# A change to a kernel

A Trainium2 kernel in raw Bass. Each change is traced through the code before it is run; then its result is given, and at the end why.

## The inputs

From the reference program:

~~~python
kernel_name = 'mk_early_fusion_embed_d2_tok_img1024_r4_65f18f'
~~~

The reference program's inputs, by name, type and shape:

~~~text
x: float32 [8, 256, 64, 2]
x_txt: int32 [8, 77]
L0_tok_log_dt: float32 [256]
L0_tok_inv_A_real: float32 [256, 64]
L0_tok_A_imag: float32 [256, 64]
L0_tok_B_ri: float32 [256, 64, 2]
L0_txt_E0: float32 [5000, 256]
L0_txt_W0: float32 [256, 256]
L0_txt_E1: float32 [5000, 64]
L0_txt_W1: float32 [64, 256]
L0_txt_E2: float32 [40257, 64]
L0_txt_W2: float32 [64, 256]
L0_attn_Wq: float32 [256, 256]
L0_attn_bq: float32 [256]
L0_attn_Wk: float32 [256, 256]
L0_attn_bk: float32 [256]
L0_attn_Wv: float32 [256, 256]
L0_attn_bv: float32 [256]
L0_attn_Wo: float32 [256, 256]
L0_attn_bo: float32 [256]
L0_attn_ln_g: float32 [256]
L0_attn_ln_b: float32 [256]
L0_ffn_Wg: float32 [4, 256, 4]
L0_ffn_bg: float32 [4, 4]
L0_ffn_W1: float32 [4, 256, 1024]
L0_ffn_b1: float32 [4, 1024]
L0_ffn_W2: float32 [4, 1024, 256]
L0_ffn_b2: float32 [4, 256]
L1_attn_Wq: float32 [256, 256]
L1_attn_bq: float32 [256]
L1_attn_Wk: float32 [256, 256]
L1_attn_bk: float32 [256]
L1_attn_Wv: float32 [256, 256]
L1_attn_bv: float32 [256]
L1_attn_Wg: float32 [256, 256]
L1_attn_bg: float32 [256]
L1_attn_Wo: float32 [256, 256]
L1_attn_bo: float32 [256]
L1_attn_gamma: float32 [256]
L1_attn_beta: float32 [256]
L1_ffn_router_w: float32 [16, 256]
L1_ffn_gate_up_proj: float32 [16, 256, 512]
L1_ffn_down_proj: float32 [16, 256, 256]
L1_ffn_shared_gate_w: float32 [1024, 256]
L1_ffn_shared_up_w: float32 [1024, 256]
L1_ffn_shared_down_w: float32 [256, 1024]
~~~

## The kernel

This version passes the check below. Parts that the changes do not touch are left out, as marked.

~~~python
from contextlib import ExitStack, contextmanager
import concourse.bass as bass
from concourse import mybir
F32 = mybir.dt.float32
F32R = mybir.dt.float32r
I32 = mybir.dt.int32
U32 = mybir.dt.uint32
ALU = mybir.AluOpType
ACT = mybir.ActivationFunctionType
AX = mybir.AxisListType
ds = bass.ds
B, SSM_ROWS, TXT_ROWS, D = 8, 256, 77, 256
S = SSM_ROWS + TXT_ROWS
CHUNK = S // 3
NCH = S // CHUNK
NT = B * NCH
T = B * S
KC = D // 128
MODES = 64
NA, NB = 8, 32
# ... lines 21 to 27 left out
    def __init__(self, eng, sem, start=0):
        self.eng, self.sem, self.start, self.n = eng, sem, start, 0
# ... lines 30 to 59 left out
    def sem(name):
        sems.append(nc.alloc_semaphore(name=prefix + name))
        return sems[-1]
# ... lines 63 to 65 left out
def embed(nc, io, h, ident, ident_ready):
    with ExitStack() as ctx:
        def sb(name, shape, dt=F32):
            return ctx.enter_context(nc.sbuf_tensor(name, shape, dt))
        def sem(name):
            return ctx.enter_context(nc.semaphore(name))
# ... lines 72 to 79 left out
        w_hi = sb("w_hi", [128, 2, NA, D])
# ... lines 81 to 84 left out
        loaded, params = sem("ssm_loaded"), sem("ssm_params")
# ... lines 86 to 107 left out
        t_loaded, w_loaded, rows_known = sem("txt_loaded"), sem("txt_wloaded"), sem("txt_rows_known")
# ... lines 109 to 123 left out
        def _(sp):
# ... lines 125 to 133 left out
            sp.dma_start(ssm_x[:, 0], io["x"].rearrange("r n c h -> (r n) c h")).then_inc(loaded, 16)
            sp.dma_start(ssm_x[0:64, 1], io["x"][1]).then_inc(loaded, 16)
            sp.dma_start(ssm_x[64:128, 1], io["x"][0]).then_inc(loaded, 16)
            sp.dma_start(ident[:], io["ident"]).then_inc(ident_ready, 16)
            sp.dma_start(txt_w, io["W_txt"]).then_inc(w_loaded, 16)
# ... lines 139 to 143 left out
        def _(act):
            for b in range(B):
                act.wait_ge(t_turned, b + 1)
                nc.scalar.copy(emb_t[:, b % 2, :], turn_ps[:, b % 2, 0:KT * TXT_ROWS]).then_inc(copied, 1)
# ... lines 148 to 150 left out
                nc.scalar.copy(res[:, b % 2, :], out_ps[0:TXT_ROWS, b % 2, 0:D]).then_inc(res_ok, 1)
# ... lines 152 to 157 left out
            for n, (j, g) in enumerate(turns):
                if n % 2:
                    act.wait_ge(turned, n + 1)
                    nc.scalar.copy(row_out(j, g), row_in(n, j)).then_inc(kept_odd, 1)
        @block.vector
        def _(v):
# ... lines 164 to 250 left out
            v.wait_ge(loaded, 48)
# ... lines 252 to 256 left out
            for p in range(2):
                v.wait_ge(placed[p], B // 2 * 16)
# ... lines 259 to 283 left out
        def _(pe):
            pe.sem_inc(multiplied, 2)
            pe.wait_ge(ident_ready, 16)
            pe.wait_ge(w_loaded, 16)
# ... lines 288 to 345 left out
def row_stats(c, src, stats, mv, n=NT):
    v = c.eng
    with v.Fori(0, n) as t:
        v.bn_stats(stats[:, ds(t, 1), :].rearrange("p o s -> p (o s)"),
                   src[:, ds(t, 1), :].rearrange("p o d -> p (o d)")).then_inc(c.sem, 1)
# ... lines 351 to 378 left out
def normalise(nc, name, src, dst_t, ident, ident_ready, known_stats=None):
    with ExitStack() as ctx:
        def sb(what, shape, dt=F32):
            return ctx.enter_context(nc.sbuf_tensor(f"{name}_{what}", shape, dt))
        def sem(what):
            return ctx.enter_context(nc.semaphore(f"{name}_{what}"))
# ... lines 385 to 394 left out
        def _(v):
# ... lines 396 to 403 left out
            with v.Fori(0, NT // U) as i:
                for p in range(U):
                    t = i * U + p
                    v.wait_ge(turned, t + 1)
                    v.tensor_scalar(rows[:, p, :], src[:, ds(t, 1), :].rearrange("p o d -> p (o d)"),
                                    mv[:, ds(t, 1), 0], small[:, 2, ds(t, 1)],
                                    ALU.subtract, ALU.mult).then_inc(rows_ok, 1)
        @block.scalar
        def _(act):
# ... lines 413 to 415 left out
            with act.Fori(0, NT // U) as i:
                for p in range(U):
                    t = i * U + p
                    act.wait_ge(turned, t + 1 + U)
                    nc.scalar.copy(dst_t[:, :, ds(t * CHUNK, CHUNK)],
                                   ps[:, p, 0:KC * CHUNK].rearrange("p (k t) -> p k t", k=KC)).then_inc(copied, 1)
        @block.tensor
        def _(pe):
            pe.wait_ge(ident_ready, 16)
            pe.sem_inc(turned, U)
            with pe.Fori(0, NT // U) as i:
                for p in range(U):
                    t = i * U + p
                    pe.wait_ge(rows_ok, t + 1)
                    pe.wait_ge(copied, t + 1)
                    for k in range(KC):
# ... lines 432 to 443 stand in the diff
        w_k = sb("w_k", [128, KC, D])
        w_o = sb("w_o", [128, KC, D])
        b_qv = sb("b_qv", [CHUNK, 2 * D])
# ... lines 447 to 450 left out
        k_max = sb("k_max", [128, KC, B])
        k_sum = sb("k_sum", [128, KC, B])
        k_inv = sb("k_inv", [128, KC, B])
# ... lines 454 to 463 left out
        loaded, dve, x_copied, projected = sem("loaded"), sem("dve"), sem("x_copied"), sem("projected")
# ... lines 465 to 467 left out
        state_mult, state_ok, out_mult, out_ok = sem("state_mult"), sem("state_ok"), sem("out_mult"), sem("out_ok")
        var_ready, root_done, n_ok, n_turned = sem("var_ready"), sem("root_done"), sem("n_ok"), sem("n_turned")
        n_t_ok, o_mult, h_ok, bias_added = sem("n_t_ok"), sem("o_mult"), sem("h_ok"), sem("bias_added")
# ... lines 471 to 473 left out
        ps = ctx.enter_context(nc.psum_tensor("la_ps", [128, 8, 512], F32))
        block = ctx.enter_context(nc.Block())
# ... lines 476 to 480 left out
        def q_part(n):
            return heads(qv[:, TQ * n:TQ * n + TQ, 0:D])
        @block.sync
        def _(sp):
            sp.dma_start(w_qv[:], io["la_w_qv"]).then_inc(loaded, 16)
            sp.dma_start(w_k[:], io["la_w_k"]).then_inc(loaded, 16)
            sp.dma_start(w_o[:], io["la_w_o"]).then_inc(loaded, 16)
            sp.dma_start(b_qv[:], io["la_b_qv"].broadcast_to([CHUNK, 2 * D])).then_inc(loaded, 16)
            sp.dma_start(b_o[:], io["la_b_o"].broadcast_to([CHUNK, D])).then_inc(loaded, 16)
            sp.dma_start(cols[:], io["la_cols"]).then_inc(loaded, 16)
            sp.dma_start(head_mask[:], io["head_mask"]).then_inc(loaded, 16)
            sp.wait_ge(zero_ok, 1)
# ... lines 493 to 498 stand in the diff
            g.memset(zeros[:], 0.0).then_inc(zero_ok, 1)
            with g.Fori(0, NT // 2) as i:
                for p in range(2):
                    t = i * 2 + p
                    g.wait_ge(projected, t + 1)
                    g.tensor_copy(x_s[:, p], x_t[:, :, ds(t * CHUNK, CHUNK)]).then_inc(x_copied, 1)
            g.wait_ge(loaded, 16 * 7)
            g.tensor_tensor(h[:], h[:], b_o[:].unsqueeze(1).broadcast_to([CHUNK, NT, D]), ALU.add).then_inc(bias_added, 1)
        @block.tensor
        def _(pe):
            for s in (projected, k_turned, state_mult, q_turned, out_mult, n_turned, o_mult):
                pe.sem_inc(s, 2)
            pe.wait_ge(loaded, 16 * 7)
            pe.wait_ge(ident_ready, 16)
# ... lines 513 to 520 left out
            with pe.Fori(0, B) as b:
                for m in range(KC):
                    pe.wait_ge(k_ok, b * KC + m + 1)
                    for k in range(KC):
                        mm = pe.matmul(ps[:, 2 + m, 0:S], w_k[:, k, 128 * m:128 * m + 128],
                                       x_t[:, k, ds(b * S, S)], start=(k == 0), stop=(k == KC - 1))
                    mm.then_inc(k_mult, 1)
            pe.wait_ge(qv_ok, NT + 4)
            pe.wait_ge(k_ok, B * KC + 2)
# ... lines 530 to 544 left out
            def state_and_output(b):
# ... lines 546 to 553 left out
                for m in range(KC):
                    pe.wait_ge(state_ok, b * KC + m + 3)
                    pe.wait_ge(q_t_ok, b * KC + m + 3)
                    pe.wait_ge(out_ok, b * KC + m + 1)
# ... lines 558 to 575 left out
            def project_pair(i):
                for p in range(2):
                    t = i * 2 + p
                    pe.wait_ge(n_t_ok, t + 3)
                    pe.wait_ge(h_ok, t + 1)
# ... lines 581 to 590 left out
        def _(act):
            for s in (k_ok, q_t_ok, out_ok, n_t_ok):
                act.sem_inc(s, 2)
            act.wait_ge(loaded, 16 * 7)
# ... lines 595 to 609 left out
            def keep_q(b):
                for m in range(KC):
                    act.wait_ge(q_turned, b * KC + m + 3)
                    act.wait_ge(out_mult, b * KC + m + 1)
                    nc.scalar.copy(q_t[:, m].rearrange("p j t -> p (j t)"), ps[:, 2 + m, 0:S]).then_inc(q_t_ok, 1)
            def keep_out(b):
                for m in range(KC):
                    act.wait_ge(out_mult, b * KC + m + 3)
                    nc.scalar.copy(out[:, ds(b * NCH, NCH), 128 * m:128 * m + 128],
                                   ps[0:CHUNK, 6 + m, 0:NCH * 128].rearrange("p (j e) -> p j e", j=NCH)).then_inc(out_ok, 1)
# ... lines 620 to 638 left out
        def _(v):
# ... lines 640 to 642 left out
            v.wait_ge(loaded, 16 * 7)
            for n in range(NQ):
# ... lines 645 to 654 left out
                v.tensor_tensor(q_part(n), q_part(n), red.unsqueeze(3).broadcast_to([CHUNK, TQ, HEADS, DH]),
                                ALU.subtract).then_inc(q_sub, 1)
# ... lines 657 to 665 left out
            v.wait_ge(k_red, B)
# ... lines 667 to 695 left out
            v.wait_ge(out_ok, B * KC + 2)
# ... lines 697 to 701 left out
            def rows_pair(i):
                for p in range(2):
                    t = i * 2 + p
                    v.wait_ge(n_turned, t + 1)
                    v.tensor_scalar(q_rows[:, p, 0:KC, :].rearrange("p k e -> p (k e)"),
                                    out[:, ds(t, 1), :].rearrange("p o d -> p (o d)"),
                                    mv[:, ds(t, 1), 0], small[:, 2, ds(t, 1)],
                                    ALU.subtract, ALU.mult).then_inc(n_ok, 1)
            def add_pair(i):
                for p in range(2):
# ... lines 712 to 714 left out
                    v.tensor_tensor(row, row, ps[0:CHUNK, 2 + p, 0:D], ALU.add).then_inc(h_ok, 1)
            def stats_pair(i):
                for p in range(2):
                    t = i * 2 + p
                    v.wait_ge(h_ok, t + 3)
                    v.bn_stats(h_stats[:, ds(t, 1), :].rearrange("p o s -> p (o s)"),
# ... lines 721 to 728 left out
EXPERTS, ROUNDS, FF = 4, 4, 1024
FT = FF // 128
NG2 = 2
GT = NT // NG2
WIN = 128
NW = (2 * GT * CHUNK + EXPERTS * (WIN - 1)) // WIN
# ... lines 735 to 747 stand in the diff
        sem = ctx.enter_context(cleared_semaphores(nc, "mo_"))
        PHASES = NG2 * ROUNDS
        GU = 2
        RING = 2 * GU
        GB = GT // GU
        ROWS_AT = 4
# ... lines 754 to 760 stand in the diff
        g_hi, g_lo = sb("g_hi", [128, 2, HALF], F32R), sb("g_lo", [128, 2, HALF], F32R)
        y = sb("y", [WIN, 2, D])
        b1 = sb("b1", [WIN, EXPERTS, FF])
        b2 = sb("b2", [WIN, EXPERTS, D])
# ... lines 765 to 768 left out
        before = sb("before", [CHUNK, 2, EXPERTS, EXPERTS])
# ... lines 770 to 781 left out
        place = sb("place", [CHUNK, NG2, 2, GT], I32)
        weight = sb("weight", [CHUNK, NG2, 2, GT])
        win_expert = sb("win_expert", [CHUNK, 1 + NG2 * NW], I32)
        mv = sb("mv", [CHUNK, NT, 2])
        small = sb("small", [CHUNK, 4, NT])
        cmp = y_rows[:, 0:2].rearrange("p a b d -> p a (b d)")[:, :, 0:GT * EXPERTS * EXPERTS].rearrange(
            "p a (t e f) -> p a t e f", e=EXPERTS, f=EXPERTS)
        win_cmp = y_rows[:, 0, 0, 0:NW * EXPERTS].rearrange("p (g e) -> p g e", e=EXPERTS)
# ... lines 790 to 796 stand in the diff
                                                              sem("x_f_ok"), sem("gate_mult"))
        gate_dve, arg_ok, tanh_ok, hot_ok, counted, place_ok = (sem("gate_dve"), sem("arg_ok"), sem("tanh_ok"), sem("hot_ok"),
                                                                sem("counted"), sem("place_ok"))
        kept_added, stats_ok, last_gathered = sem("kept_added"), sem("stats_ok"), [sem(f"last_gathered{n}") for n in range(GB)]
# ... lines 801 to 804 left out
        x_turned, x_hi_ok, x_lo_ok, hid_mult = sem("x_turned"), sem("x_hi_ok"), sem("x_lo_ok"), sem("hid_mult")
        biased, gelu_ok, g_turned = sem("biased"), sem("gelu_ok"), sem("g_turned")
        hi_ok, lo_ok, y_mult, y_ok = sem("hi_ok"), sem("lo_ok"), sem("y_mult"), sem("y_ok")
# ... lines 808 to 814 stand in the diff
        def gate_slot(j):
            return ps[:, GA, j * KC * CHUNK:(j + 1) * KC * CHUNK]
        LG_AT, COUNT_AT, SUM_AT = 0, EXPERTS * GT, 2 * EXPERTS * GT
        def row_of(grp, t):
            return h[:, grp * GT + t, :]
        def is_at(n, at):
            return isinstance(n, int) and n == at
# ... lines 822 to 832 left out
        def _(sp):
            for dst, name in ((w_g, "mo_w_g"), (b_g, "mo_b_g"), (before, "before"), (early, "early"), (numbers, "mo_numbers"),
                              (keep, "mo_keep"), (fills, "mo_fills"), (b1, "mo_b1"), (b2, "mo_b2")):
# ... lines 836 to 847 stand in the diff
                sp.wait_ge(x_turned, q + 1)
                sp.dma_start(x[:, s, :], window(x_sorted, grp, w)).then_inc(x_loaded[s], 16)
            def store(s, q, grp, w):
                sp.wait_ge(y_ok, q + 3)
                sp.dma_start(window(y_sorted, grp, w), y[:, s, :]).then_inc(y_stored[s], 16)
# ... lines 853 to 871 left out
            for grp in range(NG2):
                sp.dma_start(kept(grp), h_dram[:, grp * GT:(grp + 1) * GT, :]).then_inc(kept_loaded[grp], 16)
        @block.gpsimd
        def _(gp):
# ... lines 876 to 879 left out
            def scatter(ex, grp):
                arrived((place_ok, ex + 1), (row_ok, ex * GT + GT))
                for t in range(GT):
                    for k in range(2):
                        gp.indirect_dma_start(x_sorted[grp], bass.IndirectOffsetOnAxis(ap=place[:, grp, k, t:t + 1].bitcast(U32), axis=0),
                                              row_of(grp, t), None).then_inc(scattered, 16)
            def gather(ex, grp):
                for t in range(GT):
# ... lines 888 to 892 left out
                    for k in range(2):
                        gp.indirect_dma_start(y_rows[:, t % RING, k, :], None, y_sorted[grp],
# ... lines 895 to 905 left out
            for t in range(GT):
                for k in range(2):
                    gp.indirect_dma_start(last_rows[:, t, k, :], None, y_sorted[1],
                                          bass.IndirectOffsetOnAxis(ap=place[:, 1, k, t:t + 1].bitcast(U32), axis=0)
                                          ).then_inc(last_gathered[t // GU], 16)
        @block.tensor
# ... lines 912 to 918 stand in the diff
                    t = b * GU + j
                    pe.wait_ge(row_ok, ex * GT + t + 1)
                    for k in range(KC):
                        mm = pe.transpose(gate_slot(j)[:, k * CHUNK:(k + 1) * CHUNK], row_of(grp, t)[:, 128 * k:128 * k + 128],
                                          ident[0:CHUNK, 0:CHUNK])
# ... lines 924 to 937 left out
            def turn_x(s, q, loads):
                pe.wait_ge(x_loaded[s], loads * 16)
                pe.wait_ge(x_lo_ok, q + 2)
                for k in range(KC):
                    mm = pe.transpose(ps[:, XT, 256 * s + WIN * k:256 * s + WIN * k + WIN], x[:, s, 128 * k:128 * k + 128], ident[:])
# ... lines 943 to 945 left out
            def hidden(s, hf, q, e):
# ... lines 947 to 949 left out
                at = HALF * hf
# ... lines 951 to 962 left out
            def down(s, hf, q, e):
# ... lines 964 to 966 left out
                for f in range(HF):
                    for part, gs in ((0, g_hi), (0, g_lo), (1, g_hi)):
                        mm = pe.matmul(ps[:, Y, 256 * s:256 * s + D], gs[:, hf, 128 * f:128 * f + 128],
                                       w2[part][:, ds(e, 1), HF * hf + f, :].rearrange("p o d -> p (o d)"),
                                       start=(hf == 0 and f == 0 and part == 0 and gs is g_hi),
                                       stop=(hf == 1 and f == HF - 1 and part == 1))
                mm.then_inc(y_mult, 1)
            def phase(ph, grp, rnd):
                ex, other = ph + 1, 1 - grp
                e = expert(slot_of(grp, 0))
                for w in range(NW):
                    q, s = ph * NW + w, w % 2
                    b = w - TURN_AT
                    gating = rnd is not None and 0 <= b < GB
# ... lines 981 to 999 left out
                        down(1 - s, 1, q - 1, e_before)
                    e_before, e = e, e_next
            for b in range(GB):
# ... lines 1003 to 1009 stand in the diff
            turn_g(1, PHASES * NW * 2 - 1)
            e = expert(slot_of(1, NW - 1))
            for hf in range(2):
                down(1, hf, PHASES * NW - 1, e)
        @block.scalar
        def _(act):
# ... lines 1016 to 1022 stand in the diff
                for j in range(GU):
                    nc.scalar.copy(x_f[:, j].rearrange("p k t -> p (k t)"), gate_slot(j)).then_inc(x_f_ok, 1)
            def tanh(ex):
                act.wait_ge(arg_ok, ex + 1)
                nc.scalar.activation(cw[:], cw[:], ACT.Tanh).then_inc(tanh_ok, 1)
            def part_x(s, q):
                act.wait_ge(x_turned, q + 3)
                act.wait_ge(hid_mult, q * 2 + 2)
                nc.scalar.copy(x_hi[:, s].rearrange("p k t -> p (k t)"), ps[:, XT, 256 * s:256 * s + 256]).then_inc(x_hi_ok, 1)
# ... lines 1032 to 1034 left out
            def part_g(hf, n):
                act.wait_ge(g_turned, n + 3)
                act.wait_ge(y_mult, n + 1)
                nc.scalar.copy(g_hi[:, hf, :], ps[:, TURN + hf, :]).then_inc(hi_ok, 1)
            def phase(ph, grp, rnd):
                ex = ph + 1
                for w in range(NW):
# ... lines 1042 to 1048 left out
                    if rnd is not None and 0 <= b < GB:
                        keep_rows(ex, b)
                    gelu(1, q * 2 + 1)
# ... lines 1052 to 1065 stand in the diff
        @block.vector
        def _(v):
            for s, n in ((x_lo_ok, 2), (biased, 2), (lo_ok, 2), (y_ok, 2)):
                v.sem_inc(s, n)
            v.memset(ones[:], 1.0).then_inc(ones_ok, 1)
            c = Chain(v, dve)
            moments(c, h_stats, mv)
            v.tensor_scalar(small[:, 0, :], mv[:, :, 1], LN_EPS, None, ALU.add).then_inc(var_ready, 1)
# ... lines 1074 to 1083 stand in the diff
            def add_rows(ex, grp, b):
                ts = range(b * GU, b * GU + GU)
                for t in ts:
# ... lines 1087 to 1192 left out
            def rest_x(s, q):
                v.wait_ge(x_hi_ok, q + 1)
                v.tensor_tensor(x_lo[:, s].rearrange("p k t -> p (k t)"), ps[:, XT, 256 * s:256 * s + 256],
                                x_hi[:, s].rearrange("p k t -> p (k t)").bitcast(F32), ALU.subtract).then_inc(x_lo_ok, 1)
# ... lines 1197 to 1201 left out
            def rest_g(hf, n):
                v.wait_ge(hi_ok, n + 1)
                v.tensor_tensor(g_lo[:, hf, :], ps[:, TURN + hf, :], g_hi[:, hf, :].bitcast(F32), ALU.subtract).then_inc(lo_ok, 1)
            def expert(n):
                return v.value_load(win_expert[0:1, n:n + 1], min_val=0, max_val=EXPERTS - 1)
            def keep_y(s, q, e, stores):
                v.wait_ge(y_mult, q * 2 + 4)
                wait_if(v, y_stored[s], stores * 16)
                v.tensor_tensor(y[:, s, :], ps[:, Y, 256 * s:256 * s + D], b2[:, ds(e, 1), :].rearrange("p o d -> p (o d)"),
                                ALU.add).then_inc(y_ok, 1)
            def phase(ph, grp, rnd):
# ... lines 1213 to 1216 left out
                for w in range(NW):
# ... lines 1218 to 1224 left out
                    if 0 <= b < GB:
# ... lines 1226 to 1239 left out
                        weigh(ex, other)
                    if not is_at(q, 0):
                        keep_y(1 - s, q - 1, e_before, ph * (NW // 2) + (w - 1) // 2)
# ... lines 1243 to 1257 stand in the diff
            part = h[:, 0:GT, :]
            v.wait_ge(row_ok, (PHASES + 1) * GT)
            v.wait_ge(kept_loaded[0], 16)
            v.tensor_tensor(part, part, kept(0), ALU.add).then_inc(kept_added, 1)
            v.wait_ge(kept_added, 1)
            for t in range(GT):
                v.bn_stats(h_stats[:, t, :], h[:, t, :]).then_inc(stats_ok, 1)
            v.wait_ge(kept_loaded[1], 16)
            for b in range(GB):
# ... lines 1267 to 1275 left out
                part = slice(b * GU, (b + 1) * GU)
                v.wait_ge(row_ok, (PHASES + 1) * GT + (b + 1) * GU)
                v.tensor_tensor(h[:, GT:NT, :][:, part, :], h[:, GT:NT, :][:, part, :], kept(1)[:, part, :], ALU.add).then_inc(kept_added, 1)
                v.wait_ge(kept_added, b + 2)
                for t in ts:
                    v.bn_stats(h_stats[:, GT + t, :], h[:, GT + t, :]).then_inc(stats_ok, 1)
def retention(nc, io, h, x_t, ident):
    with ExitStack() as ctx:
        def sb(name, shape, dt=F32):
            return ctx.enter_context(nc.sbuf_tensor("re_" + name, shape, dt))
        def sem(name):
            return ctx.enter_context(nc.semaphore("re_" + name))
# ... lines 1288 to 1313 left out
        loaded, dve, x_copied, projected = sem("loaded"), sem("dve"), sem("x_copied"), sem("projected")
        qkvg_ok, turned, qk_t_ok, q_h_ok = sem("qkvg_ok"), sem("turned"), sem("qk_t_ok"), sem("q_h_ok")
        sc_mult, sc_ok, st_ok, out_mult, out_ok = sem("sc_mult"), sem("sc_ok"), sem("st_ok"), sem("out_mult"), sem("out_ok")
        gate_ok, gates_ready, var_ready, root_done = sem("gate_ok"), sem("gates_ready"), sem("var_ready"), sem("root_done")
        pool_step, stats_ok, n_ok, r_ok, n_turned, n_t_ok, o_mult, h_ok = sem("pool_step"), sem("stats_ok"), sem("n_ok"), sem("r_ok"), sem("n_turned"), sem("n_t_ok"), sem("o_mult"), sem("h_ok")
        block = ctx.enter_context(nc.Block())
        @block.sync
        def _(sp):
            sp.dma_start(w[:], io["re_w"]).then_inc(loaded, 16)
            sp.dma_start(w_o[:], io["re_w_o"]).then_inc(loaded, 16)
            sp.dma_start(bias[:], io["re_bias"].broadcast_to([CHUNK, 4 * D])).then_inc(loaded, 16)
            sp.dma_start(rows3[:], io["re_rows3"].broadcast_to([CHUNK, 3, D])).then_inc(loaded, 16)
            sp.dma_start(decay[:], io["decay"]).then_inc(loaded, 16)
            sp.dma_start(causal[:], io["causal"]).then_inc(loaded, 16)
            sp.dma_start(head_mask[:], io["head_mask"]).then_inc(loaded, 16)
            sp.dma_start(head_of[:], io["head_of"]).then_inc(loaded, 16)
# ... lines 1330 to 1346 left out
        def _(g):
            g.wait_ge(loaded, LOADED)
            def take_x(t, u):
                g.wait_ge(projected, t + 1)
                g.tensor_copy(x_s[:, u % 2], x_t[:, :, ds(t * CHUNK, CHUNK)]).then_inc(x_copied, 1)
# ... lines 1352 to 1379 left out
        def _(pe):
            for s, n in ((projected, 2), (sc_mult, 2 * NG), (out_mult, 2), (n_turned, 2), (o_mult, 2)):
                pe.sem_inc(s, n)
            pe.wait_ge(loaded, LOADED)
# ... lines 1384 to 1404 left out
            def outputs(t, u):
                j = u % NCH
                pe.wait_ge(sc_ok, t * NG + NG + 2)
                pe.wait_ge(out_ok, t + 1)
# ... lines 1409 to 1436 left out
            pe.wait_ge(out_ok, NT + 2)
# ... lines 1438 to 1446 left out
            def project_pair(i):
                for p in range(2):
                    t = i * 2 + p
                    pe.wait_ge(n_t_ok, t + 3)
                    pe.wait_ge(h_ok, t + 1)
# ... lines 1452 to 1461 left out
        def _(act):
            for s, n in ((qk_t_ok, 1), (out_ok, 2), (n_t_ok, 2)):
                act.sem_inc(s, n)
            def out_rows(t, u):
                act.wait_ge(out_mult, t + 3)
                nc.scalar.copy(one(out, t), ps[0:CHUNK, OUT + u % 2, 0:D]).then_inc(out_ok, 1)
                gate = one(vg, t)[:, D:2 * D]
                nc.scalar.activation(gate, gate, ACT.Sigmoid).then_inc(gates_ready, 1)
            def body(i, u):
# ... lines 1471 to 1473 left out
                nc.scalar.copy(qk_t[:, u % 2].rearrange("p k t -> p (k t)"), ps[:, TURN, 0:2 * KC * CHUNK]).then_inc(qk_t_ok, 1)
# ... lines 1475 to 1480 left out
            with act.Fori(0, NT // 2) as i:
                for p in range(2):
# ... lines 1483 to 1485 left out
                    nc.scalar.copy(x_s[:, p].rearrange("p k t -> p (k t)"), ps[:, p, 0:KC * CHUNK]).then_inc(n_t_ok, 1)
        @block.vector
        def _(v):
# ... lines 1489 to 1491 left out
            v.wait_ge(loaded, LOADED)
# ... lines 1493 to 1514 left out
            def out_stats(t):
                v.wait_ge(out_ok, t + 3)
# ... lines 1517 to 1536 left out
            def rows_pair(i):
                for p in range(2):
                    t = i * 2 + p
                    v.wait_ge(n_turned, t + 1)
                    v.tensor_scalar(rows[:, p, :], one(out, t), mv[:, ds(t, 1), 0], small[:, 2, ds(t, 1)],
                                    ALU.subtract, ALU.mult).then_inc(r_ok, 1)
# ... lines 1543 to 1548 left out
            def add_pair(i):
                for p in range(2):
# ... lines 1551 to 1553 left out
                    v.tensor_tensor(row, row, ps[0:CHUNK, 2 + p, 0:D], ALU.add).then_inc(h_ok, 1)
# ... lines 1555 to 1561 left out
ROWS = 128
G_TILES = (T + NEXP * (ROWS - 1)) // ROWS
SHW = ST * (2 * KC * 128 + D)
# ... lines 1565 to 1567 left out
def route_and_share(nc, io, h, x_sorted, h_sorted, h_scattered, place, tile_expert, w_gu, ident):
    with ExitStack() as ctx:
        def sb(name, shape, dt=F32):
            return ctx.enter_context(nc.sbuf_tensor("sh_" + name, shape, dt))
        def sem(name):
            return ctx.enter_context(nc.semaphore("sh_" + name))
        w_hi, w_lo = sb("w_hi", [128, SHW], F32R), sb("w_lo", [128, SHW], F32R)
# ... lines 1575 to 1598 left out
        loaded, gu_loaded, lo_ok_w, hi_ok_w = (sem("loaded"), sem("gu_loaded"),
# ... lines 1600 to 1609 left out
        y_mult, y_f_ok, back_turned, h_ok = sem("y_mult"), sem("y_f_ok"), sem("back_turned"), sem("h_ok")
        block = ctx.enter_context(nc.Block())
        WH = SHW // 2
# ... lines 1613 to 1625 left out
        def _(sp):
            for dst, name in ((router, "router"), (early, "early"), (keep, "keep"), (numbers, "numbers"), (ids, "ids")):
                src = io[name]
                sp.dma_start(dst[:], src if src.shape[0] > 1 else src.broadcast_to([CHUNK, src.shape[1]])).then_inc(loaded, 16)
# ... lines 1630 to 1635 left out
        def _(gp):
            for n in range(2):
                at = slice(WH * n, WH * n + WH)
                gp.wait_ge(hi_ok_w, n + 1)
                gp.tensor_tensor(w_lo[:, at], raw[:, at], w_hi[:, at].bitcast(F32), ALU.subtract).then_inc(lo_ok_w, 1)
# ... lines 1641 to 1647 left out
            for j in range(2 * NP - 1):
                gp.wait_ge(h_ok, j + 2)
                gp.sem_inc(pool_step, 1)
                for t in range(j * TC, (j + 1) * TC):
                    scatter_row(nc, h, h_sorted, place, t).then_inc(h_scattered, 16)
            gp.wait_ge(scattered, 16 * NT)
        @block.tensor
        def _(pe):
            for s, n in ((r_turned, 2), (lg_mult, 2), (turned, 2), (y_mult, Y_FREE), (back_turned, 1)):
                pe.sem_inc(s, n)
            pe.wait_ge(loaded, 16 * 5)
# ... lines 1659 to 1687 left out
            def back(j):
                pe.wait_ge(y_f_ok, j + 2)
                pe.wait_ge(h_ok, j + 1)
                pe.wait_ge(x_f_ok, (2 * NP if is_at(j, 2 * NP - 1) else j + 2) * TC + 2)
                for c in range(TC):
                    for m in range(KC):
                        at = 256 * (c % 2) + 128 * m
                        mm = pe.transpose(ps[0:CHUNK, XT + c // 2, at:at + 128], y_f[:, m, c * CHUNK:(c + 1) * CHUNK], ident[:])
                mm.then_inc(back_turned, 1)
            def turn(j, c):
                pe.wait_ge(rows2_ok, j * TC + c + 1)
                pe.wait_ge(x_f_ok, j * TC + c + 1)
                wait_if(pe, h_ok, j)
# ... lines 1701 to 1735 left out
        def _(act):
# ... lines 1737 to 1740 left out
            for n in range(2):
                act.wait_ge(staged[n], 16)
                nc.scalar.copy(w_hi[:, WH * n:WH * n + WH], raw[:, WH * n:WH * n + WH]).then_inc(hi_ok_w, 1)
            with act.Fori(0, NT // 2) as i:
                for p in range(2):
# ... lines 1746 to 1748 left out
                    nc.scalar.copy(x_f[:, p, 0:KC * CHUNK], ps[:, p, 0:KC * CHUNK]).then_inc(r_t_ok, 1)
# ... lines 1750 to 1754 left out
            def silu(j, k):
# ... lines 1756 to 1760 left out
                nc.scalar.copy(g_hi[:, k % 2, :], pr[:, k % 2, :]).then_inc(hi_ok, 1)
# ... lines 1762 to 1766 left out
            def part_x(j, p):
                act.wait_ge(x_f_ok, j * TC + TC + 2)
                act.wait_ge(y_mult, j * ST + 1)
                nc.scalar.copy(x_hi[:, p], x_f[:]).then_inc(x_hi_ok, 1)
            def tile(j, p):
# ... lines 1772 to 1782 left out
                nc.scalar.copy(y_f[:], ps[:, Y:Y + KC, 0:TW]).then_inc(y_f_ok, 1)
# ... lines 1784 to 1789 left out
        def _(v):
# ... lines 1791 to 1816 left out
            v.wait_ge(loaded, 16 * 5)
# ... lines 1818 to 1878 left out
            def rest_x(j, p):
                v.wait_ge(x_hi_ok, j + 1)
                v.tensor_tensor(x_lo[:, p], x_f[:], x_hi[:, p].bitcast(F32), ALU.subtract).then_inc(x_lo_ok, 1)
            def add_back(j):
# ... lines 1883 to 1885 left out
                v.tensor_tensor(out, out, ps[0:CHUNK, XT:XT + 2, :], ALU.add).then_inc(h_ok, 1)
            def tile(j, p):
                for k in range(ST + 1):
# ... lines 1889 to 1893 left out
                    if k >= 1:
# ... lines 1895 to 1897 left out
                        v.tensor_tensor(g_lo[:, (k - 1) % 2, :], pr[:, (k - 1) % 2, :], g_hi[:, (k - 1) % 2, :].bitcast(F32),
                                        ALU.subtract).then_inc(lo_ok, 1)
# ... lines 1900 to 1910 left out
def routed_experts(nc, io, h, out, x_sorted, h_sorted, h_scattered, place, tile_expert, w_gu, ident):
    with ExitStack() as ctx:
        def sb(name, shape, dt=F32):
            return ctx.enter_context(nc.sbuf_tensor("ex_" + name, shape, dt))
        def sem(name):
            return ctx.enter_context(nc.semaphore("ex_" + name))
        U = 6
        XS = 3
        w_d = sb("w_d", [128, NEXP, EF // 128, D])
        x = sb("x", [ROWS, XS, D + 1])
        h_rows = sb("h_rows", [ROWS, XS, D])
        row = sb("row", [ROWS, G_TILES], I32)
        x_t = sb("x_t", [128, 2, KC, ROWS])
# ... lines 1924 to 1928 left out
        XT, GU, PT, Y = 0, 2, 4, 6
        w_loaded, x_turned, x_t_ok, gu_mult, silu_ok = sem("w_loaded"), sem("x_turned"), sem("x_t_ok"), sem("gu_mult"), sem("silu_ok")
# ... lines 1931 to 1945 left out
        def _(sp):
            def load(q):
                wait_if(sp, x_turned, XS + q - XS + 1)
                wait_if(sp, row_ok, q - XS + 1)
                sp.dma_start(x[:, q % XS, :], x_sorted[q * ROWS:q * ROWS + ROWS, :]).then_inc(x_loaded[q % XS], 16)
            def load_h(q):
                wait_if(sp, y_ok, q - XS + 1 + 2 if q >= XS else 0)
                sp.dma_start(h_rows[:, q % XS, :], h_sorted[q * ROWS:q * ROWS + ROWS, :]).then_inc(h_loaded[q % XS], 16)
# ... lines 1954 to 1962 left out
        def _(gp):
            gp.dma_start(w_d[:], io["ex_d"]).then_inc(w_loaded, 16)
            for t in range(NT - TC, NT):
                scatter_row(nc, h, h_sorted, place, t).then_inc(h_scattered, 16)
            to = out.rearrange("c s d -> (c s) d")
            for q in range(G_TILES):
                gp.wait_ge(y_ok, q + 3)
                gp.sem_inc(pool_step, 1)
                gp.indirect_dma_start(to, bass.IndirectOffsetOnAxis(ap=row[:, q:q + 1].bitcast(U32), axis=0), y[:, q, :], None,
                                      bounds_check=T - 1, oob_is_err=False).then_inc(out_stored, 16)
            gp.wait_ge(out_stored, 16 * G_TILES)
        @block.tensor
        def _(pe):
# ... lines 1976 to 2023 left out
            pe.wait_ge(w_loaded, 16)
# ... lines 2025 to 2028 left out
        def _(act):
            for s, n in ((x_t_ok, 2), (p_t_ok, 2)):
                act.sem_inc(s, n)
            def keep_x(q, u):
                act.wait_ge(x_turned, q + 1 + XS)
                act.wait_ge(gu_mult, q + 1)
                nc.scalar.copy(x_t[:, u % 2].rearrange("p k t -> p (k t)"), ps[:, XT + u % 2, 0:KC * ROWS]).then_inc(x_t_ok, 1)
            def keep_prod(q, u):
                act.wait_ge(p_turned, q + 3)
                act.wait_ge(y_mult, q + 1)
                nc.scalar.copy(pr_t[:, u % 2].rearrange("p k t -> p (k t)"), ps[:, PT + u % 2, 0:EF]).then_inc(p_t_ok, 1)
# ... lines 2040 to 2052 left out
        def _(v):
# ... lines 2054 to 2058 left out
            def keep_y(q, i, u):
                v.wait_ge(y_mult, q + 3)
                v.wait_ge(h_loaded[u % XS], (i * (U // XS) + u // XS + 1) * 16)
                v.tensor_tensor(y[:, ds(q, 1), :].rearrange("p o d -> p (o d)"), ps[0:ROWS, Y + u % 2, 0:D], h_rows[:, u % XS, :],
# ... lines 2063 to 2073 left out
def build(nc, io, out):
    with ExitStack() as ctx:
        h = ctx.enter_context(nc.sbuf_tensor("h", [CHUNK, NT, D], F32))
        h_stats = ctx.enter_context(nc.sbuf_tensor("h_stats", [CHUNK, NT, 6], F32))
        ident = ctx.enter_context(nc.sbuf_tensor("ident", [128, 128], F32))
        ident_ready = ctx.enter_context(nc.semaphore("ident_ready"))
        mx_sorted, my_sorted = ([nc.dram_tensor(f"m{n}_sorted{grp}", (SORTED, D), F32, kind="Internal").ap()
# ... lines 2081 to 2092 stand in the diff
        place = ctx.enter_context(nc.sbuf_tensor("place", [CHUNK, NT], I32))
        tile_expert = ctx.enter_context(nc.sbuf_tensor("tile_expert", [CHUNK, G_TILES], I32))
        w_gu = ctx.enter_context(nc.sbuf_tensor("ex_w_gu", [128, NEXP, KC, 2 * EF], F32))
        h_scattered = ctx.enter_context(nc.semaphore("h_scattered"))
        route_and_share(nc, io, h, x_sorted, h_sorted, h_scattered, place, tile_expert, w_gu, ident)
        routed_experts(nc, io, h, out, x_sorted, h_sorted, h_scattered, place, tile_expert, w_gu, ident)
def host_arrays(inputs):
# ... lines 2100 to 2103 left out
    io = {
        "x": f("x").transpose(3, 2, 0, 1), "log_dt": f("L0_tok_log_dt"), "inv_A_real": f("L0_tok_inv_A_real").T,
        "A_imag": f("L0_tok_A_imag").T, "B_ri": f("L0_tok_B_ri").transpose(2, 1, 0),
        "sign": np.repeat(np.array([[1.0], [-1.0]], np.float32), MODES, axis=0),
        "x_txt": f("x_txt").T, "W_txt": np.concatenate([f("L0_txt_W0"), f("L0_txt_W1"), f("L0_txt_W2")]).reshape(3, 128, D).transpose(1, 0, 2),
        "E0": f("L0_txt_E0"), "E1": f("L0_txt_E1"), "E2": f("L0_txt_E2"),
        "la_w_qv": pairs(np.concatenate([f("L0_attn_Wq").T, f("L0_attn_Wv").T], axis=1)),
        "la_w_k": pairs(f("L0_attn_Wk").T), "la_w_o": pairs(f("L0_attn_Wo").T),
# ... lines 2112 to 2114 left out
        "mo_w": np.concatenate([
# ... lines 2116 to 2121 left out
        "before": np.stack([np.tri(EXPERTS, k=-1), np.tri(EXPERTS, k=-1).T]).astype(np.float32)[None],
# ... lines 2123 to 2141 left out
def kernel(**inputs):
# ... lines 2143 to 2145 left out
    arrays, io = {}, {}
    for name, a in host_arrays(inputs).items():
        arrays[f"in_{name}_dram"] = a
        io[name] = nc.dram_tensor(f"in_{name}_dram", a.shape, mybir.dt.from_np(a.dtype), kind="ExternalInput").ap()
# ... lines 2150 to 2153 left out
~~~

## The check

Each version is built for the chip and then run in the instruction-level simulator with its race detector on. The run must end, and the outputs must be finite and agree with the reference within bounds. A version can fail by a data race, a semaphore race, a deadlock, NaN or inf, wrong values, a read of memory that it has not written, or a refusal by the build. The simulator fills memory that was never written with NaN and refuses most reads of bytes that still belong to an earlier tile.

## Change 1, to the kernel above

~~~diff
--- before.py
+++ after.py
@@ -432,12 +432,12 @@
                         mm = pe.transpose(ps[:, p, k * CHUNK:(k + 1) * CHUNK], rows[:, p, 128 * k:128 * k + 128],
                                           ident[0:CHUNK, 0:CHUNK])
                     mm.then_inc(turned, 1)
-def linear_attention(nc, io, h, h_stats, x_t, to_zero, ident, ident_ready):
+def linear_attention(nc, io, h, h_stats, x_t, to_zero, h_dram, h_stored, room, w_room, w_loaded, ident, ident_ready):
     with ExitStack() as ctx:
         def sb(name, shape, dt=F32):
             return ctx.enter_context(nc.sbuf_tensor("la_" + name, shape, dt))
         sem = ctx.enter_context(cleared_semaphores(nc, "la_"))
-        qv = sb("qv", [CHUNK, NT, 2 * D])
+        qv = room[0:CHUNK, 0:NT * 2 * D].rearrange("p (t d) -> p t d", t=NT)
         k_t = sb("k_t", [128, KC, B, S])
         out = sb("out", [CHUNK, NT, D])
         w_qv = sb("w_qv", [128, KC, 2 * D])
@@ -493,6 +493,13 @@
             for ap in to_zero:
                 sp.dma_start(ap.rearrange("(p n) d -> p n d", p=128),
                              zeros[:, 0:ap.shape[1]].unsqueeze(1).broadcast_to([128, ap.shape[0] // 128, ap.shape[1]])).then_inc(zeroed, 16)
+            sp.wait_ge(out_ok, B * KC + 2)
+            for n in range(WPARTS):
+                at = slice((W1N + W2N) // WPARTS * n, (W1N + W2N) // WPARTS * (n + 1))
+                sp.dma_start(w_room[:, at].bitcast(F32), io["mo_w"][:, at]).then_inc(w_loaded[n], 16)
+            for n in range(NT // 4):
+                sp.wait_ge(h_ok, 4 * n + 4 + 2)
+                sp.dma_start(h_dram[:, 4 * n:4 * n + 4, :], h[:, 4 * n:4 * n + 4, :]).then_inc(h_stored[4 * n // GT], 16)
             sp.wait_ge(zeroed, 16 * len(to_zero))
         @block.gpsimd
         def _(g):
@@ -735,13 +742,14 @@
 MOST = -(-GT * CHUNK // WIN)
 SORTED = -(-NW * WIN // 128) * 128
 W1N, W2N = EXPERTS * KC * FF, EXPERTS * FT * D
+WPARTS, WSPLIT = 4, 8
 TW = 444
 NP = T // TW // 2
 TC = TW // CHUNK
 def wait_if(eng, sem, count):
     if not isinstance(count, int) or count >= 1:
         eng.wait_ge(sem, count)
-def recursive_mixture(nc, io, h, h_stats, x_sorted, y_sorted, h_dram, ident):
+def recursive_mixture(nc, io, h, h_stats, x_sorted, y_sorted, h_dram, h_stored, w_lo, w_loaded, ident):
     with ExitStack() as ctx:
         def sb(name, shape, dt=F32):
             return ctx.enter_context(nc.sbuf_tensor("mo_" + name, shape, dt))
@@ -754,7 +762,7 @@
         TURN_AT = ROWS_AT + 1
         CHOOSE_AT, PLACE_AT = TURN_AT + GB, TURN_AT + GB + 2
         HF, HALF = FT // 2, FF // 2
-        w_hi, w_lo = sb("w_hi", [128, W1N + W2N], F32R), sb("w_lo", [128, W1N + W2N], F32R)
+        w_hi = sb("w_hi", [128, W1N + W2N], F32R)
         x = sb("x", [WIN, 2, D])
         x_hi, x_lo = sb("x_hi", [128, 2, KC, WIN], F32R), sb("x_lo", [128, 2, KC, WIN], F32R)
         g = sb("g", [WIN, 2, HALF])
@@ -790,7 +798,7 @@
         fill_cmp = y_rows[:, 1, 0, 0:EXPERTS * MOST].rearrange("p (e k) -> p e k", k=MOST)
         ps = ctx.enter_context(nc.psum_tensor("mo_ps", [128, 8, 512], F32))
         HID, TURN, XT, Y, GA, GL = 0, 2, 4, 5, 6, 7
-        loaded, w_loaded, h_stored = sem("loaded"), [sem(f"w_loaded{n}") for n in range(4)], [sem("h_stored0"), sem("h_stored1")]
+        loaded, bias_loaded = sem("loaded"), sem("bias_loaded")
         ones_ok, dve, var_ready, root_done = sem("ones_ok"), sem("dve"), sem("var_ready"), sem("root_done")
         kept_loaded, w_hi_ok, w_lo_ok = [sem("kept_loaded0"), sem("kept_loaded1")], sem("w_hi_ok"), sem("w_lo_ok")
         half_added, row_ok, gate_turned, x_f_ok, gate_mult = (sem("half_added"), sem("row_ok"), sem("gate_turned"),
@@ -808,7 +816,7 @@
         block = ctx.enter_context(nc.Block())
         w1 = [w[:, 0:W1N].rearrange("p (e k f) -> p e k f", e=EXPERTS, k=KC) for w in (w_hi, w_lo)]
         w2 = [w[:, W1N:].rearrange("p (e f d) -> p e f d", e=EXPERTS, f=FT) for w in (w_hi, w_lo)]
-        WQ = (W1N + W2N) // 4
+        WS = (W1N + W2N) // WSPLIT
         last_rows = w_lo[0:CHUNK, 0:GT * 2 * D].bitcast(F32).rearrange("p (t k d) -> p t k d", k=2, d=D)
         def kept(grp):
             return w_hi[0:CHUNK, grp * GT * D:(grp + 1) * GT * D].bitcast(F32).rearrange("p (t d) -> p t d", d=D)
@@ -836,12 +844,7 @@
                 src = io[name]
                 if src.shape[0] == 1:
                     src = src.broadcast_to([dst.shape[0]] + list(src.shape[1:]))
-                sp.dma_start(dst[:], src).then_inc(loaded, 16)
-            for grp in range(NG2):
-                part = slice(grp * GT, (grp + 1) * GT)
-                sp.dma_start(h_dram[:, part, :], h[:, part, :]).then_inc(h_stored[grp], 16)
-            for n in range(4):
-                sp.dma_start(w_lo[:, WQ * n:WQ * n + WQ].bitcast(F32), io["mo_w"][:, WQ * n:WQ * n + WQ]).then_inc(w_loaded[n], 16)
+                sp.dma_start(dst[:], src).then_inc(bias_loaded if dst in (b1, b2) else loaded, 16)
             def window(halves, grp, w):
                 return halves[grp][WIN * w:WIN * w + WIN, :]
             def load(s, q, grp, w):
@@ -912,7 +915,7 @@
         def _(pe):
             for s, n in ((x_turned, 2), (hid_mult, 4), (g_turned, 2), (y_mult, 2)):
                 pe.sem_inc(s, n)
-            pe.wait_ge(loaded, 16 * 9)
+            pe.wait_ge(loaded, 16 * 7)
             def turn_rows(ex, grp, b):
                 pe.wait_ge(x_f_ok, ex * GT + b * GU + GU)
                 for j in range(GU):
@@ -1003,7 +1006,7 @@
                 turn_rows(0, 0, b)
                 logits(0, b, 0)
             count(0)
-            pe.wait_ge(w_lo_ok, 4)
+            pe.wait_ge(w_lo_ok, WSPLIT)
             pe.wait_ge(place_ok, 1)
             turn_x(0, 0, 1)
             all_phases(pe, phase)
@@ -1016,7 +1019,6 @@
             act.sem_inc(x_f_ok, GU)
             act.wait_ge(var_ready, 1)
             nc.scalar.sqrt(small[:, 1, :], small[:, 0, :]).then_inc(root_done, 1)
-            act.wait_ge(loaded, 16 * 9)
             def keep_rows(ex, b):
                 act.wait_ge(gate_turned, ex * GB + b + 1)
                 wait_if(act, gate_mult, ex * GT + b * GU)
@@ -1052,14 +1054,15 @@
                     part_g(0, q * 2)
                     if rnd is not None and w == CHOOSE_AT + 1:
                         tanh(ex)
-            act.wait_ge(h_stored[0], 16)
-            act.wait_ge(h_stored[1], 16)
+            def part_w(n):
+                act.wait_ge(w_loaded[n * WPARTS // WSPLIT], 16)
+                nc.scalar.copy(w_hi[:, WS * n:WS * n + WS], w_lo[:, WS * n:WS * n + WS].bitcast(F32)).then_inc(w_hi_ok, 1)
+            for n in range(WSPLIT - GB):
+                part_w(n)
             for b in range(GB):
                 keep_rows(0, b)
+                part_w(WSPLIT - GB + b)
             tanh(0)
-            for n in range(4):
-                act.wait_ge(w_loaded[n], 16)
-                nc.scalar.copy(w_hi[:, WQ * n:WQ * n + WQ], w_lo[:, WQ * n:WQ * n + WQ].bitcast(F32)).then_inc(w_hi_ok, 1)
             part_x(0, 0)
             all_phases(act, phase)
             part_g(1, PHASES * NW * 2 - 1)
@@ -1074,10 +1077,9 @@
             v.wait_ge(ones_ok, 1)
             v.wait_ge(root_done, 1)
             inverse_root(c, small[:, 0, :], small[:, 1, :], small[:, 2, :], small[:, 3, :])
-            v.wait_ge(loaded, 16 * 9)
-            v.wait_ge(h_stored[0], 16)
-            v.wait_ge(h_stored[1], 16)
+            v.wait_ge(loaded, 16 * 7)
             def normal_rows(grp, b):
+                v.wait_ge(h_stored[grp], 16 * (GT // 4))
                 for t in range(b * GU, b * GU + GU):
                     v.tensor_scalar(row_of(grp, t), row_of(grp, t), mv[:, grp * GT + t, 0:1], small[:, 2, grp * GT + t:grp * GT + t + 1],
                                     ALU.subtract, ALU.mult).then_inc(row_ok, 1)
@@ -1243,15 +1245,16 @@
                     e_before, e = e, e_next
             for b in range(GB):
                 normal_rows(0, b)
+            for n in range(WSPLIT):
+                at = slice(WS * n, WS * n + WS)
+                v.wait_ge(w_hi_ok, n + 1)
+                v.tensor_tensor(w_lo[:, at], w_lo[:, at].bitcast(F32), w_hi[:, at].bitcast(F32), ALU.subtract).then_inc(w_lo_ok, 1)
             for part in (choose(0, 0), set_places(0, 0)):
                 for _ in part:
                     pass
             weigh(0, 0)
-            for n in range(4):
-                at = slice(WQ * n, WQ * n + WQ)
-                v.wait_ge(w_hi_ok, n + 1)
-                v.tensor_tensor(w_lo[:, at], w_lo[:, at].bitcast(F32), w_hi[:, at].bitcast(F32), ALU.subtract).then_inc(w_lo_ok, 1)
             rest_x(0, 0)
+            v.wait_ge(bias_loaded, 32)
             all_phases(v, phase)
             rest_g(1, PHASES * NW * 2 - 1)
             keep_y(1, PHASES * NW - 1, expert(slot_of(1, NW - 1)), PHASES * (NW // 2) - 1)
@@ -2081,12 +2084,17 @@
                                  for grp in range(NG2)] for n in "xy")
         x_sorted = nc.dram_tensor("x_sorted", (G_TILES * ROWS, D + 1), F32, kind="Internal").ap()
         h_sorted = nc.dram_tensor("h_sorted", (G_TILES * ROWS, D), F32, kind="Internal").ap()
+        h_dram = nc.dram_tensor("h_rows", (CHUNK, NT, D), F32, kind="Internal").ap()
         embed(nc, io, h, ident, ident_ready)
-        with nc.sbuf_tensor("x0_t", [128, KC, T], F32) as x_t:
-            normalise(nc, "n0", h, x_t, ident, ident_ready)
-            linear_attention(nc, io, h, h_stats, x_t, mx_sorted + [x_sorted, h_sorted], ident, ident_ready)
-        h_dram = nc.dram_tensor("h_rows", (CHUNK, NT, D), F32, kind="Internal").ap()
-        recursive_mixture(nc, io, h, h_stats, mx_sorted, my_sorted, h_dram, ident)
+        h_stored = [ctx.enter_context(nc.semaphore(f"h_stored{grp}")) for grp in range(NG2)]
+        w_loaded = [ctx.enter_context(nc.semaphore(f"w_loaded{n}")) for n in range(WPARTS)]
+        with nc.sbuf_tensor("mo_w_lo", [128, W1N + W2N], F32R) as w_room:
+            pass
+        with nc.sbuf_tensor("room", [128, W1N + W2N], F32) as room:
+            with nc.sbuf_tensor("x0_t", [128, KC, T], F32) as x_t:
+                normalise(nc, "n0", h, x_t, ident, ident_ready)
+                linear_attention(nc, io, h, h_stats, x_t, mx_sorted + [x_sorted, h_sorted], h_dram, h_stored, room, w_room, w_loaded, ident, ident_ready)
+            recursive_mixture(nc, io, h, h_stats, mx_sorted, my_sorted, h_dram, h_stored, w_room, w_loaded, ident)
         with nc.sbuf_tensor("x2_t", [128, KC, T], F32) as x_t:
             normalise(nc, "n2", h, x_t, ident, ident_ready, h_stats)
             retention(nc, io, h, x_t, ident)
~~~

### Trace

1. The diff by hunk.
 - `linear_attention` takes `h_dram, h_stored, room, w_room, w_loaded`, and `qv` becomes a view of `room`.
 - SP in that block gains a wait on `out_ok`, four DMAs into `w_room`, and six DMAs from `h` to `h_dram`.
 - `WPARTS, WSPLIT = 4, 8` is added. `recursive_mixture` loses its own `w_lo`, `w_loaded` and `h_stored`, and gains `bias_loaded`. `WQ` becomes `WS`.
 - SP in the mixture drops the `h` stores and the weight loads, and sends b1 and b2 to `bias_loaded`.
 - PE waits for `loaded` 16*7 and `w_lo_ok` 8. ACT drops its `loaded` and `h_stored` waits and interleaves `part_w`.
 - DVE waits for `h_stored[grp]` in `normal_rows`, does the `w_lo` subtractions earlier, and waits for `bias_loaded`.
 - `build` creates the semaphores, an address placeholder `mo_w_lo` and `room`.

2. Sizes. W1N = 4*2*1024 = 8192 and W2N = 4*8*256 = 8192, so 16384 floats or 65536 bytes per partition. `qv` needs NT*2*D = 24*512 = 12288 floats, which fits, and "(t d)" with t=24 gives d=512. Is the view usable where `qv` was a tensor? It is sliced as `qv[:, TQ * n:TQ * n + TQ, 0:D]`. Views made the same way are sliced with `ds` in `w2[part][:, ds(e, 1), ...]`, so the indexing form exists on such a view.

3. Is `w_room` on the same bytes as `room`? `mo_w_lo` is allocated and released with an empty body, then `room` of equal size follows at once with nothing between. Scoped allocation then hands out the same range. `room` stays open over attention and mixture, so `w_hi`, x0_t and every later tensor of these two lie outside it. Weights are both written and read as `w_room`; `qv` is both written and read through `room`.

4. Space during attention. The old `qv` took 49152 bytes, `room` takes 65536: 16 KiB more. Printed residents: h 24576, h_stats 576, ident 512, room 65536, x0_t 21312, k_t 21312, out 24576, w_qv 4096, w_k 2048, w_o 2048, b_qv 4096 (2*D = 512 floats is 2048, so the correct figure is 2048), k_max, k_sum and k_inv 64 each. The sum is 168832 of about 212992 usable bytes. The unprinted buffers have about 43 KiB; their total cannot be formed. In the mixture `w_lo` and `room` are equal in size, so its sum does not grow.

5. Does the weight DMA overwrite `qv` while it is being read? SP runs `sp.wait_ge(out_ok, B * KC + 2)`, which is 18. ACT seeds `out_ok` with 2, then `keep_out` adds one per (b, m), 16 in all. Value 18 therefore needs the last copy, which follows `act.wait_ge(out_mult, b * KC + m + 3)`, for b=7, m=1 the value 18, with `out_mult` seeded 2: the last output matmul. Per the Trainium skill's TensorE page, matmuls complete in program order, so the earlier state matmuls and q transposes have finished too. The DVE work on q feeds those transposes. The normalisation afterwards reads `out` and writes `q_rows`; its allocation is in left-out lines. No printed line touches `qv` after that wait.

6. Do the `h` stores read finished rows? `stats_pair` waits `h_ok, t + 3` for row t. Rows 4n to 4n+3 need 4n+6, and the wait is `4 * n + 4 + 2`. n=0 gives 6, n=3 gives 18, n=5 gives 26 = 24+2, the final value. The bias addition on GpSimd precedes the row additions in the chain marked by `bias_added`; the wait itself is in left-out lines. Only reads of `h` remain in the block.

7. Which `h_stored`? `4 * n // GT` with GT=12 gives 0,0,0,1,1,1: 48 each. `v.wait_ge(h_stored[grp], 16 * (GT // 4))` is 48, the full sum, so the partial completions of several DMAs on one semaphore cannot satisfy it early. The first write of group 0 rows in the mixture is `normal_rows`, which is behind it.

8. Group 1 is now waited only when `normal_rows(1, b)` runs, in left-out phase lines. Group 1 must be normalised before its first gating, and `normal_rows` is the printed code that does it. The later `kept_loaded` read of `h_dram` comes after all phases, and therefore after rows that this DVE wait gates. ACT's dropped waits: `keep_rows` reads PSUM after `gate_turned`, which comes after `row_ok`, itself after `h_stored[0]`.

9. `loaded` count: w_g, b_g, before, early, numbers, keep, fills are seven, so 112. b1 and b2 give 32 on `bias_loaded`. `dst in (b1, b2)` compares the tensor objects and separates them. DVE's first use of b1 or b2 is in `all_phases`, after `v.wait_ge(bias_loaded, 32)`; `rest_x(0, 0)` reads PSUM and `x_hi`. ACT's removed wait covered nothing its printed operations read: PSUM, `cw`, `w_lo`. GpSimd's opening lines are left out.

10. ACT loop. GB = 12//2 = 6, so `range(WSPLIT - GB)` is n=0,1, then b=0..5 gives part 2..7: all eight. Each waits for `w_loaded[n * 4 // 8]`: 0,0,1,1,2,2,3,3. WS=2048 and a DMA part is 4096, so part 7 covers 14336 to 16384 inside DMA 3 (12288 to 16384). Each `w_loaded` reaches 16 from one DMA.

11. Can the new order deadlock? DVE finishes six `normal_rows`, then waits `w_hi_ok` 1..8. Part 7 on ACT needs `keep_rows(0, 5)`, which needs `gate_turned` 6 and `gate_mult` 10. PE provides these from `row_ok` and `x_f_ok` (seeded GU=2) before `count(0)`. Logits of experiment 0 cannot depend on `choose(0, 0)`, because that consumes them. Then DVE runs `choose`, PE counts, ACT reaches `tanh(0)` with all parts done. PE waits `w_lo_ok` 8 = WSPLIT increments. No cycle shows.

12. `w_lo` in-place subtraction: the DMA write is ordered to ACT by `w_loaded`, ACT's read to DVE by `w_hi_ok`, DVE's write to PE by `w_lo_ok`. Operands are two SBUF tensors both starting at partition 0, legal for VectorE. DMAs go from SP without a cast, as `bitcast(F32)` matches `mo_w`.

13. Block crossing: the stores and weight loads may still be in flight when attention ends. Their semaphores live in `build`'s context, outside the `la_` set that is cleared. The bytes, `h` and `room`, stay allocated and every new reader or writer waits as above. The clearing of the `la_` set is not printed.

14. Weighing. The riskiest access is the early weight DMA over `qv`, closed by `sp.wait_ge(out_ok, B * KC + 2)`. Remaining doubts are unprinted aliases of `qv`, unprinted `loaded` waits, and attention's total space. No printed line leads to a failure, so a pass is expected.

Verdict before the run: it passes the check (chance of passing: 82 in 100).

### Result

The version passed the check. It also gave the right result on a Trainium2 chip.

## Why change 1 passed

A near version produced NaN or inf:

~~~text
NonfiniteError: h_sorted has 1024 nan elements, 3.125%
~~~

From that version to this one:

~~~diff
--- before.py
+++ after.py
@@ -2094,5 +2094,5 @@
             with nc.sbuf_tensor("x0_t", [128, KC, T], F32) as x_t:
                 normalise(nc, "n0", h, x_t, ident, ident_ready)
-                linear_attention(nc, io, h, h_stats, x_t, mx_sorted + [x_sorted], h_dram, h_stored, room, w_room, w_loaded, ident, ident_ready)
+                linear_attention(nc, io, h, h_stats, x_t, mx_sorted + [x_sorted, h_sorted], h_dram, h_stored, room, w_room, w_loaded, ident, ident_ready)
             recursive_mixture(nc, io, h, h_stats, mx_sorted, my_sorted, h_dram, h_stored, w_room, w_loaded, ident)
         with nc.sbuf_tensor("x2_t", [128, KC, T], F32) as x_t:
~~~

The change puts `qv` and the incoming weights on the same bytes, first as `room`, then as `w_room`. The easiest break was the four early weight DMAs landing while `qv` was in use. `sp.wait_ge(out_ok, B * KC + 2)` holds them back. It needs 18, the seed of 2 plus all 16 `keep_out` copies, and each copy waits on `out_mult` for its output matmul. This rule comes from the code.

The near version differs only in the `to_zero` list, which lacks `h_sorted`. That tensor has `G_TILES * ROWS` rows. `scatter_row` fills only rows that hold a token, and each expert's last tile can have padding. `load_h` nevertheless reads all 128 rows of each tile. If nothing zeroes the tensor, the padding is unwritten memory, which the simulator fills with NaN.

The message fits: 1024 elements at 3.125% means 32768 read, one 128 by 256 tile with 4 unwritten rows of 256. Which tile is not named. In the passing version the list is `mx_sorted + [x_sorted, h_sorted]`. The SP loop over `to_zero` writes zeros everywhere, and `sp.wait_ge(zeroed, 16 * len(to_zero))` waits for 64. `h_dram` needs no zeroing, since the six stores cover all 24 row groups. The near version on a chip: not run.

The trace in hindsight. The forecast was right. Step 5 decided it, with the value 18 recounted, and step 3 supports it. The trace never examined `to_zero`, so it did not close the risk that the near version exposes. Steps 6, 8, 9 and 13 rested in part on left-out lines (the `bias_added` wait, the `normal_rows` calls in the phases, the Pool's opening, the clearing of semaphores). Steps 4 and 5 left open the full space total and possible aliases of `qv`. The passing check settles these for the simulator: the build found room and no race was reported. The separate chip run gave the right result.

To carry over. When a change rewrites a call that passes a list of DRAM buffers to be zeroed, check each scattered buffer that is later read in whole tiles: its padding rows must be written before the first read. When one buffer is laid over another, check that the new writer waits for the last reader's completion.
